# A change to a kernel

A Trainium2 kernel in raw Bass for eight cores. Each change is traced through the code before it is run; then its result is given, and at the end why.

## The inputs

From the reference program:

~~~python
kernel_name = 'mk_recurrent_d1_jaxref_2048_e7dc9e'
def setup_inputs(seed: int = 0):
    np.random.seed(seed)
    _w = jnp.asarray
    def _L0_attn_setup():
        import jax, jax.numpy as jnp
        import numpy as np
        import math
        DIM = 2048
        NUM_HEADS = 32
        HEAD_DIM = DIM // NUM_HEADS
        SEQ_LEN = 2048
        BATCH = 2
        ROPE_BASE = 10000.0
        def apply_rope(inputs, positions):
            head_dim = inputs.shape[-1]
            fraction = 2.0 * jnp.arange(head_dim // 2, dtype=inputs.dtype) / head_dim
            timescale = ROPE_BASE ** fraction
            sinusoid = positions[:, None] / timescale[None, None, :]
            sinusoid = sinusoid[..., None]
            sin = jnp.sin(sinusoid)
            cos = jnp.cos(sinusoid)
            first, second = jnp.split(inputs, 2, axis=-1)
            return jnp.concatenate([first * cos - second * sin, second * cos + first * sin], axis=-1)
        key = jax.random.key(seed)
        ks = jax.random.split(key, 9)
        s = 0.02
        inp = {'x': jax.random.normal(ks[0], (BATCH, SEQ_LEN, DIM), dtype=jnp.float32), 'wq_w': jax.random.normal(ks[1], (DIM, DIM), dtype=jnp.float32) * s, 'wq_b': jnp.zeros((DIM,), dtype=jnp.float32), 'wk_w': jax.random.normal(ks[2], (DIM, DIM), dtype=jnp.float32) * s, 'wk_b': jnp.zeros((DIM,), dtype=jnp.float32), 'wv_w': jax.random.normal(ks[3], (DIM, DIM), dtype=jnp.float32) * s, 'wv_b': jnp.zeros((DIM,), dtype=jnp.float32), 'wo_w': jax.random.normal(ks[4], (DIM, DIM), dtype=jnp.float32) * s, 'wo_b': jnp.zeros((DIM,), dtype=jnp.float32)}
        return inp
    _L0_attn_in = _L0_attn_setup()
    def _L0_ffn_setup():
        import jax, jax.numpy as jnp
        import numpy as np
        EPS = 1e-08
        def _quantize(w):
            gamma = jnp.mean(jnp.abs(w))
            return jnp.clip(jnp.round(w / (gamma + EPS)), -1.0, 1.0)
        def _bitlinear(x, w):
            return jnp.matmul(x, _quantize(w).T)
        key = jax.random.key(seed)
        k1, k2, k3, k4 = jax.random.split(key, 4)
        d, h = (2048, 5632)
        x = jax.random.normal(k1, (4, 2048, d), dtype=jnp.float32)
        w1 = jax.random.normal(k2, (h, d), dtype=jnp.float32)
        w2 = jax.random.normal(k3, (h, d), dtype=jnp.float32)
        w3 = jax.random.normal(k4, (d, h), dtype=jnp.float32)
        return {'x': x, 'w1': w1, 'w2': w2, 'w3': w3}
    _L0_ffn_in = _L0_ffn_setup()
    _d = {
        "L0_attn_x": _L0_attn_in["x"],
        "L0_attn_wq_w": _L0_attn_in["wq_w"],
        "L0_attn_wq_b": _L0_attn_in["wq_b"],
        "L0_attn_wk_w": _L0_attn_in["wk_w"],
        "L0_attn_wk_b": _L0_attn_in["wk_b"],
        "L0_attn_wv_w": _L0_attn_in["wv_w"],
        "L0_attn_wv_b": _L0_attn_in["wv_b"],
        "L0_attn_wo_w": _L0_attn_in["wo_w"],
        "L0_attn_wo_b": _L0_attn_in["wo_b"],
        "L0_ffn_w1": _L0_ffn_in["w1"],
        "L0_ffn_w2": _L0_ffn_in["w2"],
        "L0_ffn_w3": _L0_ffn_in["w3"],
    }
    _x0 = _d["L0_attn_x"]
    _d["L0_attn_x"] = jax.random.normal(jax.random.fold_in(jax.random.key(seed), 1), (8, 2048, 2048), dtype=_x0.dtype)
    del _x0
    return _d
~~~

## The kernel

This version passes the check below. Parts that the changes do not touch are left out, as marked.

~~~python
import contextlib
import numpy as np
import ml_dtypes
import concourse.bass as bass
import concourse.mybir as mybir
from concourse.bass_utils import run_bass_kernel_spmd
F32 = mybir.dt.float32
BF16 = mybir.dt.bfloat16
AF = mybir.ActivationFunctionType
ALU = mybir.AluOpType
AX = mybir.AxisListType
ESZ = {F32: 4, BF16: 2}
class Cfg:
    def __init__(self, L=2048, NH=32, H=5632):
        self.L = L
        self.NH = NH
        self.HD = 64
        self.D = NH * self.HD
        self.H = H
        self.LT = L // 128
        self.DT = self.D // 128
        self.HT = H // 128
        self.OC = self.D // 512
        self.QB = L // 512
class Region:
# ... lines 26 to 29 left out
        self.cur = 0
    def take(self, name, sh, dt):
        nb = (sh[1] * ESZ[dt] + 63) & ~63
        assert self.cur + nb <= self.size, f"{name}: region overflow {self.cur + nb} > {self.size}"
        t = self.nc.alloc_sbuf_tensor_at(name, sh, dt, offset=self.base + self.cur)
        self.cur += nb
        return t
    def reset(self):
        self.cur = 0
def build_nc(cfg: Cfg):
    L, D, H, NH = cfg.L, cfg.D, cfg.H, cfg.NH
    LT, DT, HT, OC, QB = cfg.LT, cfg.DT, cfg.HT, cfg.OC, cfg.QB
    nc = bass.Bass("TRN2", target_bir_lowering=False, detect_race_conditions=False)
    es = contextlib.ExitStack()
    x_in = nc.dram_tensor("x", [L, D], F32, kind="ExternalInput")
    w_in = {m: nc.dram_tensor(m, [D, D], F32, kind="ExternalInput") for m in ("wq", "wk", "wv", "wo")}
# ... lines 46 to 52 stand in the diff
    id_c = nc.dram_tensor("id_c", [128, 128], BF16, kind="ExternalInput")
    out_t = nc.dram_tensor("out", [L, D], F32, kind="ExternalOutput")
    wbf = {m: nc.dram_tensor(f"{m}_bf", [D, D], BF16, kind="Internal") for m in ("wq", "wk", "wv", "wo")}
    xnT_sc = nc.dram_tensor("xnT_sc", [D, L], BF16, kind="Internal")
# ... lines 57 to 81 stand in the diff
    RC = Region(nc, C_OFF, C_SZ)
    id_sb = SB("id_sb", [128, 128], BF16)
    ones_r = SB("ones_r", [1, 128], BF16)
    ones_rf = SB("ones_rf", [1, 128], F32)
# ... lines 86 to 93 stand in the diff
    th_t = SB("th_t", [1, 4], F32)
    thv = SB("thv", [128, 3], F32)
    nthv = SB("nthv", [128, 3], F32)
# ... lines 97 to 116 left out
    RB.cur = max(RB.cur, p1_end)
# ... lines 118 to 121 left out
    sqf = RB.take("sqf", [128, 512], BF16)
    rtmp2 = RB.take("rtmp2", [128, 512], BF16)
    wXT = [RC.take("wXT0", [128, DT * 512], BF16), RC.take("wXT1", [128, DT * 512], BF16)]
# ... lines 125 to 173 stand in the diff
        pstr = [PA("pstr0", [128, 1024], BF16), PA("pstr1", [128, 1024], BF16)]
# ... lines 175 to 187 left out
        ps5 = [PC("ps50", [128, 512]), PC("ps51", [128, 512])]
# ... lines 189 to 200 stand in the diff
    d_wxt = [SEM("d_wxt0"), SEM("d_wxt1")]
    d_bias = [SEM("d_bias0"), SEM("d_bias1")]
# ... lines 203 to 227 stand in the diff
    a_sd = SEM("a_ln_sqrt")
    p_tr = SEM("p_transposed")
    v_gr = SEM("v_gamma_reduced")
    v_th = SEM("v_threshold")
# ... lines 232 to 234 left out
    v_ro = SEM("v_rope")
# ... lines 236 to 245 stand in the diff
    p_sc = SEM("p_scores")
    a_ex = SEM("a_exp")
    v_mk = SEM("v_masked")
    p_cm = SEM("p_context")
    v_nv = SEM("v_normalised")
    p_bc = SEM("p_broadcast")
# ... lines 252 to 261 stand in the diff
    MAT = ("q", "k", "v")
# ... lines 263 to 272 stand in the diff
    for (n, qb, kt0) in TASKS:
        MK.append(MK[-1] + (2 if kt0 >= 4 * qb else 0))
# ... lines 275 to 277 left out
    for gi in range(2):
# ... lines 279 to 307 stand in the diff
        e.dma_start(out=sin_sb[:, :], in_=sin_c.ap()).then_inc(d_sin, 16)
        for gi in range(3 * OC):
            m, oc, wb = "w" + MAT[gi // OC], gi % OC, gi % 2
# ... lines 311 to 313 left out
            for dt in range(DT):
                e.dma_start(out=wXT[wb][:, dt * 512:(dt + 1) * 512],
                            in_=wbf[m].ap()[oc * 512:(oc + 1) * 512, dt * 128:(dt + 1) * 128],
                            transpose=True).then_inc(d_wxt[wb], 16)
# ... lines 318 to 327 left out
        for b in range(2):
            e.wait_ge(d_qkst[b], 16 * OC * LT)
# ... lines 330 to 336 left out
        for gi in range(NT + 2):
            if gi < NT and gi % 40 == 0 and gi // 40 + 1 < NH // 2:
                pm = gi // 40
# ... lines 340 to 362 stand in the diff
            if oc >= 2:
                e.wait_ge(p_o, LT * (oc - 1))
            for dt in range(DT):
                e.dma_start(out=woT[oc % 2][:, dt * 512:(dt + 1) * 512],
# ... lines 367 to 413 stand in the diff
                src, cw = gamma_src(j)
# ... lines 415 to 427 stand in the diff
                u = gi * LT + lt
# ... lines 429 to 446 left out
                    e.activation(sqf[:, :], qr[u % 2][:, :], AF.Square).then_inc(a_n2, 1)
# ... lines 448 to 456 stand in the diff
        e.wait_ge(v_nm, 9)
        for gi in range(NT + 2):
            if gi < NT:
                n, qb, kt0 = TASKS[gi]
                e.wait_ge(p_sc, gi + 1)
                if gi >= 3:
# ... lines 463 to 498 stand in the diff
                u = gi * LT + lt
                if gi == 0:
# ... lines 501 to 503 left out
                    for half in range(2):
                        if lt >= 1:
                            e.wait_ge(v_ln, LNS * (lt - 1) + 10 + half)
                        for j in range(8):
                            dt = half * 8 + j
                            ins = e.transpose(pstr[half][:, j * 128:(j + 1) * 128],
# ... lines 510 to 546 left out
        for gi in range(NT + 2):
            if gi < NT:
# ... lines 549 to 555 left out
                for j in range(2):
                    kt = kt0 + j
                    ins = e.matmul(psS[gi % 3][:, j * 512:(j + 1) * 512],
# ... lines 559 to 561 left out
            if gi >= 2:
# ... lines 563 to 572 left out
                for j in range(2):
                    kt = kt0 + j
                    vsl = bass.AP(VBUF, kt * (NH * 65) + n * 65, [[LT * NH * 65, 128], [1, 65]])
                    ins = e.matmul(psc[:, :], vsl, expb[g % 3][:, j * 512:(j + 1) * 512],
# ... lines 577 to 582 left out
        e.wait_ge(a_ex, NT)
        for oc in range(OC):
            for lt in range(LT):
# ... lines 586 to 589 left out
                if u >= 2:
                    e.wait_ge(v_o, u - 1)
                for dt in range(DT):
                    e.matmul(ps5[u % 2][:, :], CTX[:, dt * L + lt * 128:dt * L + lt * 128 + 128],
# ... lines 594 to 636 stand in the diff
                cw = gamma_src(j)[1]
# ... lines 638 to 655 stand in the diff
        e.memset(ones64[64:65, :], 1.0).then_inc(v_ms, 1)
# ... lines 657 to 659 left out
        for gi in range(3 * OC):
            oc = gi % OC
            for lt in range(LT):
# ... lines 663 to 728 left out
                else:
# ... lines 730 to 733 left out
                    vdst = bass.AP(VBUF, lt * (NH * 65) + oc * 8 * 65, [[LT * NH * 65, 128], [65, 8], [1, 64]])
                    e.wait_ge(p_mm, u + 1)
                    e.tensor_copy(vdst, pqkv[u % 3][:, :]).then_inc(v_vv, 1)
# ... lines 737 to 745 stand in the diff
                    if m >= 1:
                        e.wait_ge(v_th, 4 * m)
                    e.tensor_reduce(gacc[:, NGJ + m:NGJ + m + 1], gacc[:, GB[m]:GB[m + 1]],
                                    AX.X, ALU.add).then_inc(v_th, 1)
                    e.wait_ge(p_th, 2 * m + 1)
                    e.tensor_scalar(th_t[0:1, m:m + 1], pg[:, :], 0.5 / ne, 0.5e-8,
                                    ALU.mult, ALU.add).then_inc(v_th, 1)
                    e.wait_ge(p_th, 2 * m + 2)
                    e.tensor_copy(thv[:, m:m + 1], pb2[:, :]).then_inc(v_th, 1)
                    e.wait_ge(v_th, 4 * m + 3)
                    e.tensor_scalar_mul(nthv[:, m:m + 1], thv[:, m:m + 1], -1.0).then_inc(v_th, 1)
        for lt in range(LT):
# ... lines 758 to 776 left out
        for gi in range(NT + 2):
# ... lines 778 to 785 left out
            if gi >= 2:
                g = gi - 2
                n, qb, kt0 = TASKS[g]
                if kt0 + 2 == 4 * qb + 4:
                    q = n * QB + qb
                    e.wait_ge(p_cm, g + 1)
                    if q >= 1:
                        e.wait_ge(p_bc, q)
                    e.reciprocal(rcs[64:65, :], psc[64:65, :]).then_inc(v_nv, 1)
                    e.wait_ge(p_bc, q + 1)
                    if q >= 1:
                        e.wait_ge(v_nv, 3 * q)
                    e.tensor_copy(bcs[:, :], psbc[:, :]).then_inc(v_nv, 1)
                    e.wait_ge(v_nv, 3 * q + 2)
# ... lines 800 to 818 stand in the diff
                e.wait_ge(p_cm, NT)
# ... lines 820 to 871 stand in the diff
            oc = gi % OC
            if gi >= 2:
                e.wait_ge(p_mm, LT * (gi - 1))
            e.dma_start(out=bias_sl[gi % 2][0:1, :],
                        in_=b_in["b" + MAT[gi // OC]].ap()[0:1, oc * 512:(oc + 1) * 512]).then_inc(d_bias[gi % 2], 16)
            for lt in range(LT):
                u = gi * LT + lt
                if gi == 0:
                    e.wait_ge(v_ln, LNS * (lt + 1))
                    e.dma_start(out=bass.AP(xnT_sc, lt * 128, [[L, 128], [128 * L, DT], [1, 128]]),
                                in_=bass.AP(XNT, lt * 128, [[DT * L, 128], [L, DT], [1, 128]])).then_inc(d_xnt, 16)
                if gi < 2 * OC:
# ... lines 884 to 897 left out
                    e.tensor_tensor(tC, qeB, co, ALU.mult).then_inc(g_ro, 1)
                    e.tensor_tensor(tD, qeA, si, ALU.mult).then_inc(g_ro, 1)
# ... lines 900 to 903 left out
                    e.tensor_tensor(qrB, tC, tD, ALU.add).then_inc(g_ro, 1)
                    e.wait_ge(v_ro, 5 * u + 3)
                    e.wait_ge(g_ro, 3 * u + 3)
# ... lines 907 to 966 stand in the diff
        def _(e):
            sp_program(e)
        @block.scalar
        def _(e):
            act_program(e)
        @block.tensor
        def _(e):
            pe_program(e)
        @block.vector
        def _(e):
            dve_program(e)
        @block.gpsimd
        def _(e):
            pool_program(e)
    return nc
def make_consts(cfg: Cfg):
    L, NH, LT = cfg.L, cfg.NH, cfg.LT
# ... lines 984 to 991 left out
    sin_c = np.ascontiguousarray(
        sin.reshape(LT, 128, NH).transpose(1, 0, 2).reshape(128, LT * NH)
    ).astype(ml_dtypes.bfloat16)
# ... lines 995 to 1000 stand in the diff
    common = {
        "wq": np.ascontiguousarray(wq_, np.float32),
        "wk": np.ascontiguousarray(wk_, np.float32),
        "wv": np.ascontiguousarray(wv_, np.float32),
        "wo": np.ascontiguousarray(wo_, np.float32),
        "bq": np.ascontiguousarray(bq_, np.float32).reshape(1, -1),
# ... lines 1007 to 1015 stand in the diff
# ... lines 1016 to 1021 left out
def kernel(L0_attn_x, L0_attn_wq_w, L0_attn_wq_b, L0_attn_wk_w, L0_attn_wk_b,
           L0_attn_wv_w, L0_attn_wv_b, L0_attn_wo_w, L0_attn_wo_b,
           L0_ffn_w1, L0_ffn_w2, L0_ffn_w3):
    cfg = Cfg()
# ... lines 1026 to 1032 left out
~~~

## The check

Each version is built for the chip and then run in the instruction-level simulator with its race detector on. The run must end, and the outputs must be finite and agree with the reference within bounds. A version can fail by a data race, a semaphore race, a deadlock, NaN or inf, wrong values, a read of memory that it has not written, or a refusal by the build. The simulator fills memory that was never written with NaN and refuses most reads of bytes that still belong to an earlier tile. The race detector takes semaphore waits and drains, with what follows from them, as order. Queue order serves between TensorE's matmuls and transposes, except in the row-tile case below; on another engine it does not order a compute instruction's write after an earlier compute instruction's read, whatever the distance. It also counts as data races, when nothing orders them, two engines on one PSUM bank and 32-partition quadrant, reads included; two matmuls from different row tiles of one tiling mode into one bank and quadrant; and two Pool instructions in which different Q7 cores both read or both write the same 16 partitions, the cores being counted from each operand's start partition. A wait on an engine's compute instruction covers its earlier compute instructions. Most reads of SBUF or PSUM bytes last written under another tensor's name are refused, padding included.

## Change 1, to the kernel above

~~~diff
--- before.py
+++ after.py
@@ -46,7 +46,7 @@
     b_in = {m: nc.dram_tensor(m, [1, D], F32, kind="ExternalInput") for m in ("bq", "bk", "bv", "bo")}
     w1 = nc.dram_tensor("w1", [H, D], F32, kind="ExternalInput")
     w2 = nc.dram_tensor("w2", [H, D], F32, kind="ExternalInput")
-    w3 = nc.dram_tensor("w3", [D, H], F32, kind="ExternalInput")
+    w3 = nc.dram_tensor("w3", [H, D], F32, kind="ExternalInput")
     cos_c = nc.dram_tensor("cos_c", [128, LT * NH], BF16, kind="ExternalInput")
     sin_c = nc.dram_tensor("sin_c", [128, LT * NH], BF16, kind="ExternalInput")
     ut_c = nc.dram_tensor("ut_c", [128, 896], BF16, kind="ExternalInput")
@@ -57,25 +57,17 @@
     q_sc = nc.dram_tensor("q_sc", [L, D], BF16, kind="Internal")
     k_sc = nc.dram_tensor("k_sc", [L, D], BF16, kind="Internal")
     s_sc = nc.dram_tensor("s_sc", [L, D], BF16, kind="Internal")
-    w1q = nc.dram_tensor("w1q", [H, D], BF16, kind="Internal")
-    w2q = nc.dram_tensor("w2q", [H, D], BF16, kind="Internal")
-    w3q = nc.dram_tensor("w3q", [D, H], BF16, kind="Internal")
-    w1qT = nc.dram_tensor("w1qT", [H // 256, D * 256], BF16, kind="Internal")
-    w2qT = nc.dram_tensor("w2qT", [H // 256, D * 256], BF16, kind="Internal")
-    w3qT = nc.dram_tensor("w3qT", [D // 512, H * 512], BF16, kind="Internal")
+    hid_sc = nc.dram_tensor("hid_sc", [LT * 128, HT * 128], BF16, kind="Internal")
     def SB(n, sh, dt):
         return es.enter_context(nc.sbuf_tensor(n, sh, dt))
     def SEM(n):
         return es.enter_context(nc.semaphore(n))
-    TOP = nc.sbuf_top
+    C_SZ = 2 * DT * 1024 + 2 * (LT * NH * 2) + 2048
     A_SZ = DT * L * 2
-    B_SZ = max(HT * 1024 * 2, ((LT * NH * 65 * 2 + 63) & ~63) + 22528, 16 * D + 8 * H)
-    P4RC = H * 2 + 1024 + 1024 + 1792 + 6 * L * 2
-    C_SZ = max(max(2 * DT * 1024 + 2 * (LT * NH * 2) + 2048, P4RC) + 8192 + 4096 + 512,
-               3 * DT * 512 + 2048, 2 * HT * 512 + 8192)
-    A_OFF = TOP - A_SZ
-    B_OFF = A_OFF - B_SZ
-    C_OFF = B_OFF - C_SZ
+    B_SZ = A_SZ + 3 * 8192 + 4 * 4096
+    C_OFF = (nc.sbuf_top - C_SZ - A_SZ - B_SZ) // 64 * 64
+    A_OFF = C_OFF + C_SZ
+    B_OFF = A_OFF + A_SZ
     nc.sbuf_top = C_OFF
     RA = Region(nc, A_OFF, A_SZ)
     RB = Region(nc, B_OFF, B_SZ)
@@ -86,8 +78,7 @@
     ones_cf = SB("ones_cf", [128, 1], F32)
     GW = 1024
     NG1 = HT * (D // GW)
-    W3G = (H + GW - 1) // GW
-    NG3 = DT * W3G
+    NG3 = HT * (D // GW)
     NGJ = 2 * NG1 + NG3
     GB = [0, NG1, 2 * NG1, NGJ]
     gacc = SB("gacc", [128, NGJ + 4], F32)
@@ -125,49 +116,40 @@
     cos_sb = RC.take("cos_sb", [128, LT * NH], BF16)
     sin_sb = RC.take("sin_sb", [128, LT * NH], BF16)
     bias_sl = [RC.take("bias_sl0", [1, 512], BF16), RC.take("bias_sl1", [1, 512], BF16)]
-    RC.cur = max(RC.cur, P4RC)
-    dch = [RC.take("dch0", [128, 1024], F32), RC.take("dch1", [128, 1024], F32)]
-    q2a = RC.take("q2a", [128, 1024], BF16)
-    q2c = RC.take("q2c", [128, 1024], BF16)
     RA.reset()
     CTX = RA.take("CTX", [128, DT * L], BF16)
     RB.cur = vb_save
     expb = [RB.take(f"expb{i}", [128, 1024], BF16) for i in range(3)]
     RC.reset()
-    H2 = H // 2
-    rpb = [RC.take(f"rpb_{i}", [128, H2], BF16) for i in range(2)]
     rcs = RC.take("rcs", [128, 512], BF16)
     bcs = RC.take("bcs", [64, 512], BF16)
     ut_sb = RC.take("ut_sb", [128, 896], BF16)
     qtb = [RC.take(f"qtb{i}", [128, L], BF16) for i in range(3)]
     ktb = [RC.take(f"ktb{i}", [128, L], BF16) for i in range(3)]
-    W3W = H // 4
-    w3ch_rel = RB.cur
-    w3ch = RB.take("w3ch", [128, W3W], F32)
-    w3qa = RB.take("w3qa", [128, W3W], BF16)
-    w3qc = RB.take("w3qc", [128, W3W], BF16)
-    D2 = D // 2
-    rpb3 = [RB.take(f"rpb3_{i}", [128, D2], BF16) for i in range(2)]
-    RB.cur = 0
-    woT = [RB.take("woT0", [128, DT * 512], BF16), RB.take("woT1", [128, DT * 512], BF16)]
-    stile = [RB.take("st0", [128, 512], BF16), RB.take("st1", [128, 512], BF16)]
-    bias5 = [RB.take("bias5_0", [1, 512], BF16), RB.take("bias5_1", [1, 512], BF16)]
-    RA.reset()
-    RB.cur = 0
     RC.reset()
-    XNT2 = RA.take("XNT2", [128, DT * L], BF16)
-    HIDT = RB.take("HIDT", [128, HT * 1024], BF16)
-    w12b = [RC.take(f"w12b{i}", [128, DT * 256], BF16) for i in range(3)]
-    sgb = RC.take("sgb", [128, 256], BF16)
-    x2b = RC.take("x2b", [128, 256], BF16)
-    RC.cur = 0
-    w3b = [RC.take(f"w3b_{i}", [128, HT * 256], BF16) for i in range(2)]
-    RC.cur = max(RC.cur, 3 * ((DT * 512 + 63) & ~63) + 2 * 512)
-    gb6 = RC.take("gb6", [128, 256], BF16)
-    sob = [RC.take("sob0", [128, 256], BF16), RC.take("sob1", [128, 256], BF16)]
-    xob = [RC.take("xob0", [128, 256], F32), RC.take("xob1", [128, 256], F32)]
-    oub = [RC.take("oub0", [128, 256], F32), RC.take("oub1", [128, 256], F32)]
-    sgf6 = RC.take("sgf6", [128, 256], F32)
+    woT = [RC.take("woT0", [128, DT * 512], BF16), RC.take("woT1", [128, DT * 512], BF16)]
+    stile = [RC.take("st0", [128, 512], BF16), RC.take("st1", [128, 512], BF16)]
+    bias5 = [RC.take("bias5_0", [1, 512], BF16), RC.take("bias5_1", [1, 512], BF16)]
+    HH = HT // 2
+    w3a = [nc.alloc_sbuf_tensor_at(f"w3a{i}", [128, 1024], BF16,
+                                   offset=(A_OFF + i * 2048 if i < 32 else C_OFF + (i - 32) * 2048)) for i in range(HT)]
+    RC.cur = 12 * 2048
+    w3s = [RC.take(f"w3s{i}", [128, 512], F32) for i in range(2)]
+    hidb = [RC.take(f"hidb{i}", [128, 512], BF16) for i in range(4)]
+    sgb = [RC.take(f"sgb{i}", [128, 512], F32) for i in range(2)]
+    RB.reset()
+    XNT2 = RB.take("XNT2", [128, DT * L], BF16)
+    stg = [RB.take(f"stg{i}", [128, DT * 128], F32) for i in range(3)]
+    wb = [RB.take(f"wb{i}", [128, DT * 128], BF16) for i in range(4)]
+    RB.reset()
+    w3b = [RB.take(f"w3b{i}", [128, 1024], BF16) for i in range(32)]
+    hch = [RB.take(f"hch{i}", [128, HH * 128], BF16) for i in range(3)]
+    xob = RB.take("xob", [128, 1024], F32)
+    sob = RB.take("sob", [128, 1024], BF16)
+    RB.cur = A_SZ + 3 * 8192
+    w3b += [RB.take(f"w3b{i}", [128, 1024], BF16) for i in range(32, 40)]
+    RC.cur = 12 * 2048 + 2 * 2048
+    w3b += [RC.take(f"w3b{i}", [128, 1024], BF16) for i in range(40, HT)]
     with contextlib.ExitStack() as ps_a:
         def PA(n, sh, dt=F32):
             return ps_a.enter_context(nc.psum_tensor(n, sh, dt))
@@ -189,12 +171,12 @@
     with contextlib.ExitStack() as ps_d:
         def PD(n, sh):
             return ps_d.enter_context(nc.psum_tensor(n, sh, F32))
-        p61 = [PD(f"p61_{i}", [128, 512]) for i in range(2)]
-        p62 = [PD(f"p62_{i}", [128, 512]) for i in range(2)]
+        px1 = [PD(f"px1_{i}", [128, 512]) for i in range(4)]
+        px2 = [PD(f"px2_{i}", [128, 512]) for i in range(4)]
     with contextlib.ExitStack() as ps_e:
         def PE_(n, sh):
             return ps_e.enter_context(nc.psum_tensor(n, sh, F32))
-        p63 = [PE_(f"p63_{i}", [128, 2048]) for i in range(2)]
+        po = [PE_(f"po_{i}", [128, 1024]) for i in range(4)]
     d_id, d_cos, d_sin, d_ut = SEM("d_id"), SEM("d_cos"), SEM("d_sin"), SEM("d_ut")
     d_cast = {m: SEM("d_cast_" + m) for m in ("wq", "wk", "wv", "wo")}
     d_x = [SEM("d_x0"), SEM("d_x1")]
@@ -203,25 +185,19 @@
     d_gch = [SEM("d_gch0"), SEM("d_gch1")]
     d_xnt = SEM("d_xnt_st")
     d_qkst = [SEM("d_qkst0"), SEM("d_qkst1")]
-    d_dch = [SEM("d_dch0"), SEM("d_dch1")]
-    d_wqst = SEM("d_wqst")
-    d_rpb = [SEM("d_rpb0"), SEM("d_rpb1")]
-    d_rpst = [SEM("d_rpst0"), SEM("d_rpst1")]
-    d_w3ch = SEM("d_w3ch")
-    d_w3st = SEM("d_w3st")
-    d_rp3 = [SEM("d_rp30"), SEM("d_rp31")]
-    d_rp3st = [SEM("d_rp3st0"), SEM("d_rp3st1")]
     d_qt = [SEM(f"d_qt{i}") for i in range(3)]
     d_kt = [SEM(f"d_kt{i}") for i in range(3)]
     d_wo = [SEM("d_wo0"), SEM("d_wo1")]
     d_b5 = [SEM("d_b50"), SEM("d_b51")]
     d_sst = [SEM("d_sst0"), SEM("d_sst1")]
     d_xnt2 = SEM("d_xnt2")
-    d_w12 = [SEM(f"d_w12{i}") for i in range(3)]
-    d_w3b = [SEM("d_w3b0"), SEM("d_w3b1")]
-    d_xob = [SEM("d_xob0"), SEM("d_xob1")]
-    d_sob = [SEM("d_sob0"), SEM("d_sob1")]
-    d_out = [SEM("d_out0"), SEM("d_out1")]
+    d_stg = [SEM(f"d_stg{i}") for i in range(3)]
+    d_w3s = [SEM("d_w3s0"), SEM("d_w3s1")]
+    d_hst = [SEM(f"d_hid_st{i}") for i in range(4)]
+    d_hch = [SEM(f"d_hch{i}") for i in range(3)]
+    d_xob = SEM("d_xob")
+    d_sob = SEM("d_sob")
+    d_out = SEM("d_out")
     v_ms = SEM("v_memsets")
     v_ln = SEM("v_ln")
     a_sq = SEM("a_ln_square")
@@ -236,10 +212,6 @@
     g_ro = SEM("g_rope")
     a_n2 = SEM("a_qk_square")
     v_vv = SEM("v_v_evicted")
-    a_qa = SEM("a_w12_sign")
-    v_qt = SEM("v_w12_ternary")
-    a_w3 = SEM("a_w3_sign")
-    v_w3 = SEM("v_w3_ternary")
     v_nm = SEM("v_bound")
     p_nm = SEM("p_bound")
     a_nm = SEM("a_bound")
@@ -252,10 +224,12 @@
     p_o = SEM("p_oproj")
     v_o = SEM("v_oproj")
     p_f1, p_f2 = SEM("p_x1"), SEM("p_x2")
+    v_q = SEM("v_w12_ternary")
+    v_q3 = SEM("v_w3_ternary")
     a_sg = SEM("a_sigmoid")
-    v_x2 = SEM("v_x2")
     v_hd = SEM("v_hidden")
     p_w = SEM("p_down")
+    p_hc = SEM("p_hidden_read")
     a_g = SEM("a_silu")
     v_sg = SEM("v_gated")
     v_ou = SEM("v_out")
@@ -263,10 +237,6 @@
     invD = 1.0 / D
     LNS = 11
     NMS = 6 + LT
-    NQJ = 2 * HT * 2
-    NRP = 2 * DT * 2
-    NW3Q = DT * 4
-    NW3R = HT * 2
     TASKS = [(n, qb, kt0) for n in range(NH) for qb in range(QB) for kt0 in range(0, 4 * qb + 4, 2)]
     NT = len(TASKS)
     MK = [0]
@@ -279,29 +249,20 @@
         G_AFTER[gi] = min(30, NGJ - gj)
         gj += G_AFTER[gi]
     G_AFTER[2] = NGJ - gj
-    NEARLY = 10 * (3 * OC - 3)
-    BG = ([("quant", j) for j in range(NEARLY, NQJ)] + [("repack", r) for r in range(NRP)]
-          + [("w3q", k) for k in range(NW3Q)] + [("w3r", r) for r in range(NW3R)])
-    def background(tick):
-        if tick % 15:
-            return []
-        return BG[(tick // 15 - 1) * 8:(tick // 15) * 8]
-    assert (NT + 2) // 15 * 8 >= len(BG)
+    NW = 2 * HT
+    NU = HT * 4
+    NP = HT * 4
+    NN = 2 * LT
+    NK = 2 * NN
     def gamma_src(j):
-        if j < 2 * NG1:
-            wsrc = w1 if j < NG1 else w2
-            jj = j % NG1
-            return wsrc.ap()[(jj // 2) * 128:(jj // 2) * 128 + 128, (jj % 2) * GW:(jj % 2) * GW + GW], GW
-        jj = j - 2 * NG1
-        c0 = (jj % W3G) * GW
-        cw = min(GW, H - c0)
-        return w3.ap()[(jj // W3G) * 128:(jj // W3G) * 128 + 128, c0:c0 + cw], cw
-    def quant_slice(j, a, b):
-        t = a if j < NQJ // 2 else b
-        jj = j % (NQJ // 2)
-        return t.ap()[(jj // 2) * 128:(jj // 2) * 128 + 128, (jj % 2) * 1024:(jj % 2) * 1024 + 1024]
-    def w3_slice(k, t):
-        return t.ap()[(k // 4) * 128:(k // 4) * 128 + 128, (k % 4) * W3W:(k % 4) * W3W + W3W]
+        wsrc = (w1, w2, w3)[j // NG1]
+        jj = j % NG1
+        return wsrc.ap()[(jj // 2) * 128:(jj // 2) * 128 + 128, (jj % 2) * GW:(jj % 2) * GW + GW], GW
+    def w3_piece(j):
+        half, ht, q = j // (2 * HT), (j // 2) % HT, j % 2
+        return ht, half * 1024 + q * 512, (w3a, w3b)[half][ht][:, q * 512:(q + 1) * 512]
+    def out_slice(n, t):
+        return t.ap()[(n % LT) * 128:(n % LT) * 128 + 128, (n // LT) * 1024:(n // LT) * 1024 + 1024]
     def sp_program(e):
         e.dma_start(out=id_sb[:, :], in_=id_c.ap()).then_inc(d_id, 16)
         e.dma_start(out=cos_sb[:, :], in_=cos_c.ap()).then_inc(d_cos, 16)
@@ -340,23 +301,6 @@
                 if pm >= 2:
                     e.wait_ge(p_sc, (pm - 1) * 40)
                 qk_loads(pm + 1)
-            for kind, r in background(gi + 1):
-                if kind == "repack":
-                    mi, dt, hf = r // (2 * DT), (r // 2) % DT, r % 2
-                    e.wait_ge(d_wqst, 16 * (NQJ // 2) * (mi + 1))
-                    if r >= 2:
-                        e.wait_ge(d_rpst[r % 2], 16 * (r // 2))
-                    e.dma_start(out=rpb[r % 2][:, 0:H2],
-                                in_=(w1q, w2q)[mi].ap()[hf * H2:(hf + 1) * H2, dt * 128:(dt + 1) * 128],
-                                transpose=True).then_inc(d_rpb[r % 2], 16)
-                elif kind == "w3r":
-                    ht, hf = r // 2, r % 2
-                    e.wait_ge(d_w3st, 16 * NW3Q)
-                    if r >= 2:
-                        e.wait_ge(d_rp3st[r % 2], 16 * (r // 2))
-                    e.dma_start(out=rpb3[r % 2][:, 0:D2],
-                                in_=w3q.ap()[hf * D2:(hf + 1) * D2, ht * 128:(ht + 1) * 128],
-                                transpose=True).then_inc(d_rp3[r % 2], 16)
         e.wait_ge(p_cm, NT)
         e.wait_ge(d_cast["wo"], 16)
         for oc in range(OC):
@@ -367,47 +311,59 @@
                             in_=wbf["wo"].ap()[oc * 512:(oc + 1) * 512, dt * 128:(dt + 1) * 128],
                             transpose=True).then_inc(d_wo[oc % 2], 16)
         e.wait_ge(d_xnt, 16 * LT)
-        e.wait_ge(p_o, OC * LT)
         for dt in range(DT):
             e.dma_start(out=XNT2[:, dt * L:(dt + 1) * L],
                         in_=xnT_sc.ap()[dt * 128:(dt + 1) * 128, :]).then_inc(d_xnt2, 16)
-        e.wait_ge(v_nv, 3 * NH * QB)
-        e.wait_ge(v_mk, MK[NT])
-        for b in range(2):
-            e.wait_ge(d_rpst[b], 16 * (NRP // 2))
-            e.wait_ge(d_rp3st[b], 16 * (NW3R // 2))
-        for lb in range(2):
-            for hc in range(HT // 2):
-                for k in range(2):
-                    i = (lb * (HT // 2) + hc) * 2 + k
-                    if i >= 3:
-                        e.wait_ge((p_f1, p_f2)[(i - 3) % 2], 4 * ((i - 3) // 2 + 1))
-                    if lb == 1 and hc == 0:
-                        e.wait_ge(p_w, 8)
-                    e.dma_start(out=w12b[i % 3][:, :],
-                                in_=bass.AP((w1qT, w2qT)[k], hc * (D * 256),
-                                            [[256, 128], [128 * 256, DT], [1, 256]])).then_inc(d_w12[i % 3], 16)
-            for ob2 in range(4):
-                y = lb * 4 + ob2
-                for h in range(2):
-                    if ob2 == 0:
-                        e.wait_ge(p_f1, 88 * (lb + 1))
-                        e.wait_ge(p_f2, 88 * (lb + 1))
-                        e.wait_ge(v_hd, 176 * (lb + 1))
-                    elif y >= 1:
-                        e.wait_ge(p_w, 2 * y)
-                    e.dma_start(out=w3b[h][:, :],
-                                in_=bass.AP(w3qT, ob2 * (H * 512) + h * (HT // 2) * 128 * 512,
-                                            [[512, 128], [128 * 512, HT // 2], [1, 512]])).then_inc(d_w3b[h], 16)
-                for ltq in range(2):
-                    for i8 in range(8):
-                        n = ((lb * 4 + ob2) * 2 + ltq) * 8 + i8
-                        lo = lb * 1024 + (ltq * 4 + i8 // 2) * 128
-                        ob = ob2 * 2 + i8 % 2
-                        if n >= 2:
-                            e.wait_ge(v_ou, n - 1)
-                        e.dma_start(out=xob[n % 2][:, :],
-                                    in_=x_in.ap()[lo:lo + 128, ob * 256:(ob + 1) * 256]).then_inc(d_xob[n % 2], 16)
+        def w12_load(i):
+            if i >= 3:
+                e.wait_ge(v_q, 2 * (i - 2))
+            e.dma_start(out=stg[i % 3][:, :],
+                        in_=(w1, w2)[i % 2].ap()[(i // 2) * 128:(i // 2) * 128 + 128, :]).then_inc(d_stg[i % 3], 16)
+        def w3_load(j):
+            ht, c0, _ = w3_piece(j)
+            if j >= 2:
+                e.wait_ge(v_q3, 2 * (j - 1))
+            e.dma_start(out=w3s[j % 2][:, :],
+                        in_=w3.ap()[ht * 128:(ht + 1) * 128, c0:c0 + 512]).then_inc(d_w3s[j % 2], 16)
+        def hid_load(k):
+            lt, half = (k // 2) % LT, k % 2
+            e.wait_ge(d_hst[lt // 4], 16 * (HH if k == 0 else HT))
+            if k < 3:
+                e.wait_ge(v_q, 2 * NW)
+            else:
+                e.wait_ge(p_hc, k - 2)
+            e.dma_start(out=hch[k % 3][:, :],
+                        in_=hid_sc.ap()[lt * 128:(lt + 1) * 128,
+                                        half * HH * 128:(half + 1) * HH * 128]).then_inc(d_hch[k % 3], 16)
+        for i in range(3):
+            w12_load(i)
+        e.wait_ge(p_o, OC * LT)
+        e.wait_ge(d_sst[0], 16 * (OC * LT // 2))
+        e.wait_ge(d_sst[1], 16 * (OC * LT // 2))
+        w3_load(0)
+        w3_load(1)
+        for ht in range(HT):
+            for k in range(2):
+                if 2 * ht + 3 + k < NW:
+                    w12_load(2 * ht + 3 + k)
+                w3_load(2 * ht + 2 + k)
+        for k in range(3):
+            hid_load(k)
+        for n in range(NN):
+            if n < LT:
+                for j in range(2 * HT + 2 + n * 6, min(2 * HT + 2 + n * 6 + 6, NP)):
+                    w3_load(j)
+            if n >= 1:
+                e.wait_ge(d_out, 16 * n)
+            else:
+                e.wait_ge(v_q, 2 * NW)
+            e.dma_start(out=xob[:, :], in_=out_slice(n, x_in)).then_inc(d_xob, 16)
+            if n >= 1:
+                e.wait_ge(v_sg, n)
+            e.dma_start(out=sob[:, :], in_=out_slice(n, s_sc)).then_inc(d_sob, 16)
+            for k in (2 * n + 3, 2 * n + 4):
+                if k < NK:
+                    hid_load(k)
     def act_program(e):
         def gamma_loads(j0, k):
             for j in range(j0, j0 + k):
@@ -415,13 +371,6 @@
                 if j >= 2:
                     e.wait_ge(v_gr, j - 1)
                 e.dma_start(out=gch[j % 2][:, 0:cw], in_=src).then_inc(d_gch[j % 2], 16)
-        def quant(j):
-            e.wait_ge(d_dch[j % 2], 16 * (j // 2 + 1))
-            e.wait_ge(v_th, 4 * (j // (NQJ // 2)) + 4)
-            if j >= 1:
-                e.wait_ge(v_qt, 2 * j)
-            e.activation(q2a[:, :], dch[j % 2][:, :], AF.Sign,
-                         bias=nthv[:, j // (NQJ // 2):j // (NQJ // 2) + 1]).then_inc(a_qa, 1)
         gj = 0
         for gi in range(3 * OC):
             for lt in range(LT):
@@ -448,9 +397,6 @@
             if gi < 3:
                 gamma_loads(gj, G_AFTER[gi])
                 gj += G_AFTER[gi]
-            else:
-                for j in range(10 * (gi - 3), 10 * (gi - 2)):
-                    quant(j)
         for i in range(2):
             e.wait_ge(v_nm, 3 + i)
             e.activation(mx[:, 2 + i:3 + i], mx[:, i:i + 1], AF.Sqrt).then_inc(a_nm, 1)
@@ -463,36 +409,38 @@
                     e.wait_ge(p_cm, gi - 2)
                 e.activation(expb[gi % 3][:, :], psS[gi % 3][:, :], AF.Exp,
                              bias=negm[:, n:n + 1], scale=0.125).then_inc(a_ex, 1)
-            for kind, k in background(gi + 1):
-                if kind == "quant":
-                    quant(k)
-                elif kind == "w3q":
-                    e.wait_ge(d_w3ch, 16 * (k + 1))
-                    if k >= 1:
-                        e.wait_ge(v_w3, 2 * k)
-                    e.activation(w3qa[:, :], w3ch[:, :], AF.Sign, bias=nthv[:, 2:3]).then_inc(a_w3, 1)
         for oc in range(OC):
             for lt in range(LT):
                 u = oc * LT + lt
                 e.wait_ge(v_o, u + 1)
                 e.dma_start(out=s_sc.ap()[lt * 128:(lt + 1) * 128, oc * 512:(oc + 1) * 512],
                             in_=stile[u % 2][:, :]).then_inc(d_sst[u % 2], 16)
-        for lb in range(2):
-            for f in range(88 * lb, 88 * lb + 88):
-                for sub in range(2):
-                    e.wait_ge(p_f1, f + 1)
-                    if 2 * f + sub >= 1:
-                        e.wait_ge(v_hd, 2 * f + sub)
-                    e.activation(sgb[:, :], p61[f % 2][:, sub * 256:sub * 256 + 256], AF.Sigmoid,
-                                 scale=0.5).then_inc(a_sg, 1)
-            for t in range(8 * lb, 8 * lb + 8):
-                for i8 in range(8):
-                    n = t * 8 + i8
-                    e.wait_ge(p_w, t + 1)
-                    if n >= 1:
-                        e.wait_ge(v_sg, n)
-                    e.activation(gb6[:, :], p63[t % 2][:, i8 * 256:i8 * 256 + 256], AF.Silu,
-                                 scale=0.5).then_inc(a_g, 1)
+        def hid_store(u):
+            ht, lb = u // 4, u % 4
+            e.wait_ge(v_hd, u + 1)
+            e.dma_start(out=bass.AP(hid_sc, lb * 4 * 128 * HT * 128 + ht * 128,
+                                    [[HT * 128, 128], [128 * HT * 128, 4], [1, 128]]),
+                        in_=hidb[lb][:, :].rearrange("p (a c) -> p a c", a=4)).then_inc(d_hst[lb], 16)
+        for u in range(NU):
+            e.wait_ge(p_f1, u + 1)
+            if u >= 2:
+                e.wait_ge(v_hd, u - 1)
+            else:
+                e.wait_ge(d_sst[u % 2], 16 * (OC * LT // 2))
+            e.activation(sgb[u % 2][:, :], px1[u % 4][:, :], AF.Sigmoid).then_inc(a_sg, 1)
+            if u >= 1:
+                hid_store(u - 1)
+        hid_store(NU - 1)
+        def out_store(n):
+            e.wait_ge(v_ou, n + 1)
+            e.dma_start(out=out_slice(n, out_t), in_=xob[:, :]).then_inc(d_out, 16)
+        for n in range(NN):
+            e.wait_ge(p_w, n + 1)
+            e.activation(po[n % 4][:, :], po[n % 4][:, :], AF.Silu).then_inc(a_g, 1)
+            if n >= 1:
+                out_store(n - 1)
+        out_store(NN - 1)
+        e.wait_ge(d_out, 16 * NN)
     def pe_program(e):
         for gi in range(3 * OC):
             for lt in range(LT):
@@ -594,43 +542,41 @@
                              woT[oc % 2][:, dt * 512:(dt + 1) * 512], start=(dt == 0), stop=False)
                 e.matmul(ps5[u % 2][:, :], ones_r[:, :], bias5[oc % 2][0:1, :],
                          start=False, stop=True).then_inc(p_o, 1)
-        for lb in range(2):
-            for f in range(88 * lb, 88 * lb + 88):
-                hc, htl, ls = f // 4, (f // 2) % 2, f % 2
-                lo = lb * 1024 + ls * 512
-                if f == 0:
-                    e.wait_ge(d_xnt2, 16 * DT)
-                    e.wait_ge(v_o, OC * LT)
-                if f == 88:
-                    e.wait_ge(a_g, 64)
-                for k, (pp, sem) in enumerate(((p61, p_f1), (p62, p_f2))):
-                    i = hc * 2 + k
-                    if f % 4 == 0:
-                        e.wait_ge(d_w12[i % 3], 16 * (i // 3 + 1))
-                    if f % 88 >= 2:
-                        e.wait_ge(v_hd, 2 * (f - 1))
-                    for dt in range(DT):
-                        ins = e.matmul(pp[f % 2][:, :],
-                                       w12b[i % 3][:, dt * 256 + htl * 128:dt * 256 + htl * 128 + 128],
-                                       XNT2[:, dt * L + lo:dt * L + lo + 512],
-                                       start=(dt == 0), stop=(dt == DT - 1))
-                    ins.then_inc(sem, 1)
-            for t in range(8 * lb, 8 * lb + 8):
-                y, ltq = t // 2, t % 2
-                e.wait_ge(v_hd, 176 * (lb + 1))
-                if t >= 2:
-                    e.wait_ge(a_g, 8 * (t - 1))
-                for h in range(2):
-                    e.wait_ge(d_w3b[h], 16 * (y + 1))
-                    for htl in range(HT // 2):
-                        ht = h * (HT // 2) + htl
-                        for lt4 in range(4):
-                            ltl = ltq * 4 + lt4
-                            ins = e.matmul(p63[t % 2][:, lt4 * 512:(lt4 + 1) * 512],
-                                           HIDT[:, ht * 1024 + ltl * 128:ht * 1024 + ltl * 128 + 128],
-                                           w3b[h][:, htl * 512:(htl + 1) * 512],
-                                           start=(ht == 0), stop=(ht == HT - 1))
-                ins.then_inc(p_w, 1)
+        e.wait_ge(d_xnt2, 16 * DT)
+        e.wait_ge(v_o, OC * LT)
+        for u in range(NU):
+            ht, lb = u // 4, u % 4
+            for k, (pp, sem) in enumerate(((px1, p_f1), (px2, p_f2))):
+                i = 2 * ht + k
+                if lb == 0:
+                    e.wait_ge(v_q, 2 * (i + 1))
+                if u >= 4:
+                    e.wait_ge(v_hd, u - 3)
+                for dt in range(DT):
+                    ins = e.matmul(pp[u % 4][:, :], wb[i % 4][:, dt * 128:(dt + 1) * 128],
+                                   XNT2[:, dt * L + lb * 512:dt * L + (lb + 1) * 512],
+                                   start=(dt == 0), stop=(dt == DT - 1))
+                ins.then_inc(sem, 1)
+        e.wait_ge(v_hd, NU)
+        for n in range(NN):
+            if n == LT:
+                e.wait_ge(v_q3, 2 * NP)
+            elif n == 0:
+                e.wait_ge(v_q3, NP)
+            if n >= 4:
+                e.wait_ge(v_ou, n - 3)
+            for half in range(2):
+                k = 2 * n + half
+                e.wait_ge(d_hch[k % 3], 16 * (k // 3 + 1))
+                for h in range(HH):
+                    ht = half * HH + h
+                    for c in range(2):
+                        ins = e.matmul(po[n % 4][:, c * 512:(c + 1) * 512],
+                                       hch[k % 3][:, h * 128:(h + 1) * 128],
+                                       (w3a, w3b)[n // LT][ht][:, c * 512:(c + 1) * 512],
+                                       start=(ht == 0), stop=(ht == HT - 1))
+                ins.then_inc(p_hc, 1)
+            e.nop().then_inc(p_w, 1)
     def dve_program(e):
         def gamma_reduce(j0, k):
             for j in range(j0, j0 + k):
@@ -638,18 +584,6 @@
                 e.wait_ge(d_gch[j % 2], 16 * (j // 2 + 1))
                 e.tensor_reduce(gacc[:, j:j + 1], gch[j % 2][:, 0:cw], AX.X, ALU.add,
                                 apply_absolute_value=True).then_inc(v_gr, 1)
-        def quant(j):
-            m = j // (NQJ // 2)
-            e.wait_ge(d_dch[j % 2], 16 * (j // 2 + 1))
-            if j >= 1:
-                e.wait_ge(d_wqst, 16 * j)
-            e.wait_ge(v_th, 4 * m + 4)
-            e.tensor_scalar(q2c[:, :], dch[j % 2][:, :], nthv[:, m:m + 1], 2.0,
-                            ALU.is_ge, ALU.mult).then_inc(v_qt, 1)
-            e.wait_ge(a_qa, j + 1)
-            e.wait_ge(v_qt, 2 * j + 1)
-            e.scalar_tensor_tensor(q2c[:, :], q2c[:, :], -1.0, q2a[:, :],
-                                   ALU.add, ALU.add).then_inc(v_qt, 1)
         e.memset(ones_r[:, :], 1.0).then_inc(v_ms, 1)
         e.memset(ones_rf[:, :], 1.0).then_inc(v_ms, 1)
         e.memset(ones_cf[:, :], 1.0).then_inc(v_ms, 1)
@@ -737,9 +671,6 @@
             if gi < 3:
                 gamma_reduce(gj, G_AFTER[gi])
                 gj += G_AFTER[gi]
-            else:
-                for j in range(10 * (gi - 3), 10 * (gi - 2)):
-                    quant(j)
             if gi == 2:
                 for m, ne in enumerate((H * D, H * D, D * H)):
                     e.wait_ge(v_gr, NGJ)
@@ -800,19 +731,6 @@
                     e.tensor_tensor(CTX[(n % 2) * 64:(n % 2) * 64 + 64,
                                         (n // 2) * L + qb * 512:(n // 2) * L + (qb + 1) * 512],
                                     psc[0:64, :], bcs[:, :], ALU.mult).then_inc(v_nv, 1)
-            for kind, k in background(gi + 1):
-                if kind == "quant":
-                    quant(k)
-                elif kind == "w3q":
-                    e.wait_ge(d_w3ch, 16 * (k + 1))
-                    if k >= 1:
-                        e.wait_ge(d_w3st, 16 * k)
-                    e.tensor_scalar(w3qc[:, :], w3ch[:, :], nthv[:, 2:3], 2.0,
-                                    ALU.is_ge, ALU.mult).then_inc(v_w3, 1)
-                    e.wait_ge(a_w3, k + 1)
-                    e.wait_ge(v_w3, 2 * k + 1)
-                    e.scalar_tensor_tensor(w3qc[:, :], w3qc[:, :], -1.0, w3qa[:, :],
-                                           ALU.add, ALU.add).then_inc(v_w3, 1)
         for u in range(OC * LT):
             e.wait_ge(p_o, u + 1)
             if u == 0:
@@ -820,52 +738,56 @@
             if u >= 2:
                 e.wait_ge(d_sst[u % 2], 16 * (u // 2))
             e.tensor_copy(stile[u % 2][:, :], ps5[u % 2][:, :]).then_inc(v_o, 1)
-        for lb in range(2):
-            for f in range(88 * lb, 88 * lb + 88):
-                ht, ls = (f // 2) % HT, f % 2
-                for sub in range(2):
-                    k = 2 * f + sub
-                    e.wait_ge(p_f2, f + 1)
-                    if k >= 1:
-                        e.wait_ge(v_hd, k)
-                    e.tensor_scalar_mul(x2b[:, :], p62[f % 2][:, sub * 256:sub * 256 + 256],
-                                        0.5).then_inc(v_x2, 1)
-                    if k == 0:
-                        e.wait_ge(d_sst[0], 16 * (OC * LT // 2))
-                        e.wait_ge(d_sst[1], 16 * (OC * LT // 2))
-                        e.wait_ge(d_rp3st[0], 16 * (NW3R // 2))
-                        e.wait_ge(d_rp3st[1], 16 * (NW3R // 2))
-                        e.wait_ge(p_o, OC * LT)
-                    if lb == 1 and f == 88:
-                        e.wait_ge(p_w, 8)
-                    e.wait_ge(a_sg, k + 1)
-                    e.wait_ge(v_x2, k + 1)
-                    e.tensor_mul(HIDT[:, ht * 1024 + ls * 512 + sub * 256:ht * 1024 + ls * 512 + sub * 256 + 256],
-                                 sgb[:, :], x2b[:, :]).then_inc(v_hd, 1)
-            for n in range(64 * lb, 64 * lb + 64):
-                e.wait_ge(a_g, n + 1)
-                e.wait_ge(d_sob[n % 2], 16 * (n // 2 + 1))
-                if n >= 1:
-                    e.wait_ge(v_ou, n)
-                e.tensor_mul(sgf6[:, :], gb6[:, :], sob[n % 2][:, :]).then_inc(v_sg, 1)
-                e.wait_ge(d_xob[n % 2], 16 * (n // 2 + 1))
-                e.wait_ge(v_sg, n + 1)
-                if n >= 2:
-                    e.wait_ge(d_out[n % 2], 16 * (n // 2))
-                e.tensor_add(oub[n % 2][:, :], sgf6[:, :], xob[n % 2][:, :]).then_inc(v_ou, 1)
+        def w12_quant(i):
+            k = i % 2
+            e.wait_ge(d_stg[i % 3], 16 * (i // 3 + 1))
+            if i >= 4:
+                e.wait_ge((p_f1, p_f2)[k], 4 * (i // 2 - 1))
+            e.tensor_scalar(wb[i % 4][:, :], stg[i % 3][:, :], nthv[:, k:k + 1], 1.0,
+                            ALU.is_ge, ALU.subtract).then_inc(v_q, 1)
+            e.wait_ge(v_q, 2 * i + 1)
+            e.scalar_tensor_tensor(wb[i % 4][:, :], stg[i % 3][:, :], thv[:, k:k + 1], wb[i % 4][:, :],
+                                   ALU.is_gt, ALU.add).then_inc(v_q, 1)
+        def w3_quant(j):
+            dst = w3_piece(j)[2]
+            e.wait_ge(d_w3s[j % 2], 16 * (j // 2 + 1))
+            e.tensor_scalar(dst, w3s[j % 2][:, :], nthv[:, 2:3], 1.0,
+                            ALU.is_ge, ALU.subtract).then_inc(v_q3, 1)
+            e.wait_ge(v_q3, 2 * j + 1)
+            e.scalar_tensor_tensor(dst, w3s[j % 2][:, :], thv[:, 2:3], dst,
+                                   ALU.is_gt, ALU.add).then_inc(v_q3, 1)
+        e.wait_ge(v_th, 12)
+        w12_quant(0)
+        w12_quant(1)
+        e.wait_ge(p_o, OC * LT)
+        e.wait_ge(d_sst[0], 16 * (OC * LT // 2))
+        e.wait_ge(d_sst[1], 16 * (OC * LT // 2))
+        for u in range(NU):
+            ht, lb = u // 4, u % 4
+            e.wait_ge(p_f2, u + 1)
+            e.wait_ge(a_sg, u + 1)
+            if u >= 4:
+                e.wait_ge(d_hst[lb], 16 * ht)
+            e.tensor_tensor(hidb[lb][:, :], sgb[u % 2][:, :], px2[u % 4][:, :], ALU.mult).then_inc(v_hd, 1)
+            if lb < 2:
+                if 2 * ht + 2 + lb < NW:
+                    w12_quant(2 * ht + 2 + lb)
+            else:
+                w3_quant(2 * ht + lb - 2)
+        for b in range(4):
+            e.wait_ge(d_hst[b], 16 * HT)
+        e.wait_ge(p_f2, NU)
+        for n in range(NN):
+            if n < LT:
+                for j in range(2 * HT + n * 6, min(2 * HT + n * 6 + 6, NP)):
+                    w3_quant(j)
+            e.wait_ge(a_g, n + 1)
+            e.wait_ge(d_sob, 16 * (n + 1))
+            e.tensor_tensor(po[n % 4][:, :], po[n % 4][:, :], sob[:, :], ALU.mult).then_inc(v_sg, 1)
+            e.wait_ge(d_xob, 16 * (n + 1))
+            e.wait_ge(v_sg, n + 1)
+            e.tensor_tensor(xob[:, :], po[n % 4][:, :], xob[:, :], ALU.add).then_inc(v_ou, 1)
     def pool_program(e):
-        def quant_load(j):
-            if j >= 2:
-                e.wait_ge(a_qa, j - 1)
-                e.wait_ge(v_qt, 2 * (j - 2) + 1)
-            e.dma_start(out=dch[j % 2][:, :], in_=quant_slice(j, w1, w2)).then_inc(d_dch[j % 2], 16)
-        def quant(j):
-            if j == 0:
-                quant_load(0)
-            if j + 1 < NQJ:
-                quant_load(j + 1)
-            e.wait_ge(v_qt, 2 * j + 2)
-            e.dma_start(out=quant_slice(j, w1q, w2q), in_=q2c[:, :]).then_inc(d_wqst, 16)
         for m in ("wq", "wk", "wv", "wo"):
             e.dma_start(out=wbf[m].ap(), in_=w_in[m].ap()).then_inc(d_cast[m], 16)
         for gi in range(3 * OC):
@@ -907,60 +829,12 @@
                     dst = q_sc if gi < OC else k_sc
                     e.dma_start(out=dst.ap()[lt * 128:(lt + 1) * 128, oc * 512:(oc + 1) * 512],
                                 in_=q_r[:, :]).then_inc(d_qkst[u % 2], 16)
-            if gi >= 3:
-                for j in range(10 * (gi - 3), 10 * (gi - 2)):
-                    quant(j)
-        e.wait_ge(v_nm, 9)
-        for gi in range(NT + 2):
-            for kind, k in background(gi + 1):
-                if kind == "quant":
-                    quant(k)
-                elif kind == "repack":
-                    mi, dt, hf = k // (2 * DT), (k // 2) % DT, k % 2
-                    e.wait_ge(d_rpb[k % 2], 16 * (k // 2 + 1))
-                    e.dma_start(out=bass.AP((w1qT, w2qT)[mi], dt * 128 * 256 + hf * (H2 // 256) * (D * 256),
-                                            [[256, 128], [D * 256, H2 // 256], [1, 256]]),
-                                in_=bass.AP(rpb[k % 2], 0, [[H2, 128], [256, H2 // 256], [1, 256]])
-                                ).then_inc(d_rpst[k % 2], 16)
-                elif kind == "w3q":
-                    if k >= 1:
-                        e.wait_ge(a_w3, k)
-                        e.wait_ge(v_w3, 2 * k - 1)
-                    e.dma_start(out=w3ch[:, :], in_=w3_slice(k, w3)).then_inc(d_w3ch, 16)
-                    e.wait_ge(v_w3, 2 * k + 2)
-                    e.dma_start(out=w3_slice(k, w3q), in_=w3qc[:, :]).then_inc(d_w3st, 16)
-                else:
-                    ht, hf = k // 2, k % 2
-                    e.wait_ge(d_rp3[k % 2], 16 * (k // 2 + 1))
-                    e.dma_start(out=bass.AP(w3qT, ht * 128 * 512 + hf * (D2 // 512) * (H * 512),
-                                            [[512, 128], [H * 512, D2 // 512], [1, 512]]),
-                                in_=bass.AP(rpb3[k % 2], 0, [[D2, 128], [512, D2 // 512], [1, 512]])
-                                ).then_inc(d_rp3st[k % 2], 16)
         e.wait_ge(p_cm, NT)
         for oc in range(OC):
             if oc >= 2:
                 e.wait_ge(p_o, LT * (oc - 1))
             e.dma_start(out=bias5[oc % 2][0:1, :],
                         in_=b_in["bo"].ap()[0:1, oc * 512:(oc + 1) * 512]).then_inc(d_b5[oc % 2], 16)
-        def out_slice(n, t):
-            lb, ob2, ltq, i8 = n // 64, (n // 16) % 4, (n // 8) % 2, n % 8
-            lo = lb * 1024 + (ltq * 4 + i8 // 2) * 128
-            ob = ob2 * 2 + i8 % 2
-            return t.ap()[lo:lo + 128, ob * 256:(ob + 1) * 256]
-        def out_store(n):
-            e.wait_ge(v_ou, n + 1)
-            e.dma_start(out=out_slice(n, out_t), in_=oub[n % 2][:, :]).then_inc(d_out[n % 2], 16)
-        e.wait_ge(d_sst[0], 16 * (OC * LT // 2))
-        e.wait_ge(d_sst[1], 16 * (OC * LT // 2))
-        for n in range(128):
-            if n >= 2:
-                e.wait_ge(v_sg, n - 1)
-            e.dma_start(out=sob[n % 2][:, :], in_=out_slice(n, s_sc)).then_inc(d_sob[n % 2], 16)
-            if n >= 1:
-                out_store(n - 1)
-        out_store(127)
-        e.wait_ge(d_out[0], 16 * 64)
-        e.wait_ge(d_out[1], 16 * 64)
     with nc.allow_low_precision(reason="bf16 transposes and bf16 staging by design"), \
          nc.Block() as block:
         @block.sync
@@ -995,6 +869,9 @@
     ut = (np.arange(896)[None, :] >= 384 + np.arange(128)[:, None]).astype(ml_dtypes.bfloat16)
     ident = np.eye(128, dtype=ml_dtypes.bfloat16)
     return cos_c, sin_c, ut, ident
+def up_layout(cfg, w):
+    w = np.asarray(w, np.float32).reshape(cfg.HT, 128, cfg.DT, 128)
+    return np.ascontiguousarray(w.transpose(0, 3, 2, 1)).reshape(cfg.H, cfg.D)
 def make_in_maps(cfg, x_all, wq_, bq_, wk_, bk_, wv_, bv_, wo_, bo_, w1_, w2_, w3_,
                  n_cores):
     cos_c, sin_c, ut, ident = make_consts(cfg)
@@ -1007,9 +884,9 @@
         "bk": np.ascontiguousarray(bk_, np.float32).reshape(1, -1),
         "bv": np.ascontiguousarray(bv_, np.float32).reshape(1, -1),
         "bo": np.ascontiguousarray(bo_, np.float32).reshape(1, -1),
-        "w1": np.ascontiguousarray(w1_, np.float32),
-        "w2": np.ascontiguousarray(w2_, np.float32),
-        "w3": np.ascontiguousarray(w3_, np.float32),
+        "w1": up_layout(cfg, w1_),
+        "w2": up_layout(cfg, w2_),
+        "w3": np.ascontiguousarray(np.asarray(w3_, np.float32).T),
         "cos_c": cos_c, "sin_c": sin_c, "ut_c": ut, "id_c": ident,
     }
     xs = np.ascontiguousarray(np.asarray(x_all, np.float32))
~~~

### Trace

1. The diff, hunk by hunk.
- DRAM: `w3` becomes `[H, D]`; the ternary scratch tensors go and `hid_sc` is added.
- Regions: order is now C, A, B; `C_SZ`, `B_SZ` change; `NG3 = HT * 2`.
- SBUF takes: `dch`, `q2a`, `q2c`, `rpb`, `rpb3` and w3 staging go. `woT`, `stile`, `bias5` move from RB to RC. New: `w3a`, `w3s`, `hidb`, `sgb`, `XNT2` (in RB), `stg`, `wb`, `hch`, `xob`, `sob`.
- PSUM: `px1`, `px2` (4 banks each), `po` (4 tensors of 2 banks).
- Semaphores: quantise and repack ones go; `d_stg`, `d_w3s`, `d_hst`, `d_hch`, `v_q`, `v_q3`, `p_hc` are added.
- SP, ACT, PE, DVE, Pool: the background work goes; the FFN is rewritten with on-the-fly ternary weights.
- Host: `up_layout` for w1 and w2, and w3 transposed.

2. Space. New: A = 16·2048·2 = 65536. C = 32768 + 2048 + 2048 = 36864. B = 65536 + 24576 + 16384 = 106496. Sum 208896. Old: 65536 + 90112 + 53248 = 208896. The total is unchanged, and `gacc` shrinks from 276 to 268 columns. No growth beyond a possible rounding of under 64 bytes.

3. Region C layouts, relative bytes.
- Phase 1: `wXT` 0..32768, `cos_sb` and `sin_sb` to 34816, `bias_sl` to 36864. Exactly full.
- Attention: `rcs` 0..1024, `bcs` 1024..2048, `ut_sb` 2048..3840, `qtb` and `ktb` 3840..28416.
- Projection: `woT0` 0..16384, `woT1` 16384..32768, `stile` 32768..34816, `bias5` 34816..36864.
- FFN: `w3a32..43` 0..24576, `w3s` to 28672, `hidb` to 32768, `sgb0` 32768..34816, `sgb1` to 36864.
All fit. In the old version `woT` lay in RB at 0, where the other occupant was the data that the context matmuls read, so the guards of the move need a check.

4. Do the waits before the `woT` loads cover `rcs` and `bcs`? SP runs `e.wait_ge(p_cm, NT)`, `e.wait_ge(d_cast["wo"], 16)`, then for oc = 0 goes straight to `e.dma_start(out=woT[oc % 2][:, dt * 512:(dt + 1) * 512], ...)`; the only other guard is for `oc >= 2`. The dt = 0 load writes bytes 0..1024 of all partitions, which is `rcs`. The dt = 1 load writes 1024..2048, which is `bcs`.
The last task is (31, 3, 14), with `kt0 + 2 == 4 * qb + 4` (16 = 16), so q = 127 is finished at g = NT - 1. DVE then does `e.wait_ge(p_cm, g + 1)`, which is the same value NT, and only afterwards `e.reciprocal(rcs[64:65, :], psc[64:65, :])`. It waits for `p_bc` 128, writes `bcs[:, :]`, and reads `bcs` in the `CTX` multiply.
Thus the SP loads and these DVE accesses are all released by the same `p_cm` value NT. Nothing on SP waits for `v_nv` or `p_bc` there. The removed SP line `e.wait_ge(v_nv, 3 * NH * QB)` stood later, for other buffers. `d_cast["wo"]` is a Pool cast issued at the start and says nothing about DVE. The DMA write to `woT0` and the DVE write to `rcs` are unordered on every schedule. The same holds for the broadcast matmul that reads `rcs` and for both accesses to `bcs`. The pair stays open.

5. Other attention buffers under `woT`. `qtb` and `ktb` are read by score matmuls, which precede the last context matmul on TensorE. `ut_sb` serves masking, ahead of the last context matmul. `p_cm` at NT covers those. `bias5` at 34816 lies beyond 28416, over the long-finished `bias_sl`.

6. `sgb` over `stile`. `sgb0` is 2048 bytes and covers both `st0` and `st1`. For u = 0, ACT waits `p_f1` at 1 and `d_sst[0]` at 512, not `d_sst[1]`. The first `p_f1` needs `v_q` 2, `d_xnt2` and `v_o` 64; DVE's `w12_quant(0)` comes ahead of its own `d_sst` waits. So the last store from `stile[1]` may still be reading while ACT writes `sgb0`. ACT issued that store, but the Trainium skill orders a DMA only by its completion semaphore. This is a second unordered pair, met later.

7. `XNT2` in RB at 0..65536: SP reaches it after `p_o` 32 (oc = 3), hence after the context matmuls. `stg` at 65536 overlaps the end of the values and `expb`, read before `p_cm` NT. `wb` is first written at `w12_quant(0)`, after all attention work on DVE. Closed by those waits.

8. Quantise counts. `w12_load(i)` waits `v_q >= 2*(i-2)`, so slot i%3 is free. `wb[i%4]` for i = 4 waits `p_f1 >= 4`, the four uses of i = 0. `w3_load(j)` waits `2*(j-1)`. The interleave loads up to j = 89 while DVE has quantised up to 87: `w3_load(89)` needs 176 = 2·88, met by the last u. No cycle is seen. The ternary value is (x >= -t) - 1 + (x > t): -1, 0 or 1.

9. Down phase. `hch` lies on `stg`, guarded by `v_q` 176; `xob` and `sob` end at 88576, under 90112. `w3b0..31` over `XNT2` and `w3b32..39` over `wb` are written after `e.wait_ge(p_f2, NU)`. `w3b40..43` over `hidb` and `sgb` come after the four `d_hst` waits. Each `po` uses two banks, reused after `v_ou` n - 3.

10. `e.nop().then_inc(p_w, 1)` releases ACT on `po`. The Trainium skill (PSUM page) states that a nop's increment may fire while the preceding matmul is in flight, since the sequencer waits only for dispatch. `p_hc` sits on the matmul, but ACT waits on `p_w` alone. Whether the detector counts a nop as covering earlier matmuls is not shown; on the chip it is unsafe.

11. Weighing. Step 4 comes first in time and needs no special schedule: DVE must write `rcs` after the very event that releases the overwriting DMA. Steps 6 and 10 come later and are less certain or masked by it. A damaged `rcs` or `bcs` could also appear as a read under another name or as wrong values, but the unordered accesses come before that. The forecast is a data race on `woT0` against `rcs` and `bcs` at the end of attention.

Verdict before the run: it fails with a data race (chance of passing: 4 in 100).

### Result

The version failed with a data race.

~~~text
RaceCondition: Single-core race (core 0)
WRITE(rcs_69) without proper synchronization with prior op WRITE(woT0_78) that updates d_wo0 to 16, but this WRITE only waited on d_wo0 >= 0. The prior op is SDMA packets on HWDGE queue of SP (qSPDynamicHW) engines 0,1,2,3,4,5,6,7,8,9,10,11,12,13,14,15 (#244 on engine 0).
Prior Instruction I-509 :  SP DmaTransposeAnt out=[dt.bfloat16@woT0_78_set:[[8192, 128], [1, 512]]] in=[dt.bfloat16@wo_bf_set:[[2048, 512], [1, 128]]] tile_src_rows=16 tile_src_cols=128  update:S[d_wo0]+=16
Current Instruction I-28776 : DVE Reciprocal out=[dt.bfloat16@rcs_69_set+32768:[[512, 1], [1, 512]]] in=[dt.float32@psc_set+32768:[[512, 1], [1, 512]]]  update:S[v_normalised]++1
~~~

## Trying a fix

Step 4 found this: rcs_69 is written by the DVE Reciprocal and woT0_78 by the SP transpose counted on d_wo0, both released by `p_cm`. A repair supplies `v_nv` at 384, 3 for each of 128 blocks, before the loads. Steps 6 and 10 are mended too.

~~~diff
--- before.py
+++ after.py
@@ -303,4 +303,5 @@
                 qk_loads(pm + 1)
         e.wait_ge(p_cm, NT)
+        e.wait_ge(v_nv, 3 * NH * QB)
         e.wait_ge(d_cast["wo"], 16)
         for oc in range(OC):
@@ -427,5 +428,6 @@
                 e.wait_ge(v_hd, u - 1)
             else:
-                e.wait_ge(d_sst[u % 2], 16 * (OC * LT // 2))
+                e.wait_ge(d_sst[0], 16 * (OC * LT // 2))
+                e.wait_ge(d_sst[1], 16 * (OC * LT // 2))
             e.activation(sgb[u % 2][:, :], px1[u % 4][:, :], AF.Sigmoid).then_inc(a_sg, 1)
             if u >= 1:
@@ -436,5 +438,5 @@
             e.dma_start(out=out_slice(n, out_t), in_=xob[:, :]).then_inc(d_out, 16)
         for n in range(NN):
-            e.wait_ge(p_w, n + 1)
+            e.wait_ge(p_hc, 2 * (n + 1))
             e.activation(po[n % 4][:, :], po[n % 4][:, :], AF.Silu).then_inc(a_g, 1)
             if n >= 1:
@@ -577,5 +579,4 @@
                                        start=(ht == 0), stop=(ht == HT - 1))
                 ins.then_inc(p_hc, 1)
-            e.nop().then_inc(p_w, 1)
     def dve_program(e):
         def gamma_reduce(j0, k):
~~~

The last `v_nv` follows the `bcs` multiply, which follows the broadcast read of `rcs`, so all accesses under `woT0` end first. DVE needs no `woT` load to get there, so no cycle arises. `sgb0` now waits for both `stile` stores. `p_hc` reaches 2n + 2 on the last matmul of tile n, so Silu starts on finished sums. No buffer grows. The remaining risk is a hidden fault in the feed-forward part, which has not yet run. Chance of passing: 80 in 100.

The patched version passed the check.

The run confirms that the patched order satisfies the check; the patched version was not run on a chip. The `v_nv` wait cures the reported fault. It gives up any overlap of the first `woT` loads with the last normalisation. The two `d_sst` waits at u = 1 repeat those at u = 0. The `d_sst` and `p_hc` hunks were not tested alone. `p_w` stays declared but unused.

## Why change 1 failed

The deciding rule is the Trainium skill's, on its page "Trainium Architecture — The Big Picture": engines run in parallel, and unsynchronised access to the same memory is a real hazard. Before the change `woT` lay in RB, and the later loads over `rcs` and `bcs` in RC, those of `w12b` and `w3b`, stood behind `e.wait_ge(v_nv, 3 * NH * QB)`. A chip could lose reciprocals or transposed `wo` weights, depending on which access lands last; that was not run.

The trace in hindsight. Step 4 decided it. Steps 2 and 3 hold as well: the byte sums, 208896 among them, recount correctly. Step 3's account of what lay in RB under the old `woT`, and step 5's masking and score reads, rest partly on left-out lines. Step 1 lists `XNT2`, `sgb`, `xob` and `sob` as new, but the removed lines show buffers of those names already; the change moves or resizes them.

Step 6's second pair (`sgb0` over `st1`, with only `d_sst[0]` awaited) is real by the printed lines. The patched version waits for both `d_sst` semaphores before the first two sigmoids. Step 10's `e.nop().then_inc(p_w, 1)` is gone as well, and ACT now waits on `p_hc` at 2·(n + 1), an increment carried by a matmul. The failing run reached neither place, so how the checker treats such a nop stays open.

To carry over. When a buffer moves to another region, list the last readers and writers of the bytes it now covers, and check that the first write to those bytes is ordered after their completion, directly or through other waits, and not only after an event that also releases them.
